# A change to a kernel

A Trainium2 kernel in raw Bass. Each change is traced through the code before it is run; then its result is given, and at the end why.

## The kernel

This version passes the check below. Parts that the changes do not touch are left out, as marked.

~~~python
# ... lines 1 to 3 stand in the diff
import concourse.bass as bass
from concourse import mybir
F32 = mybir.dt.float32
BF16 = mybir.dt.bfloat16
U32 = mybir.dt.uint32
ALU = mybir.AluOpType
ACT = mybir.ActivationFunctionType
AX = mybir.AxisListType
P = 128
D = 256
KD = D // P
NB, S = 8, 256
T = NB * S
NT = T // P
BLK = 512
NBLK = T // BLK
TPB = BLK // P
LN_EPS = 1e-5
NH, HD, TAPS = 16, 128, 4
# ... lines 23 to 35 stand in the diff
NP = NB // 2
NM = 3
# ... lines 38 to 44 left out
FC = -(-TOP1 * F1 // P)
# ... lines 46 to 58 left out
def build(nc, a, out):
    with ExitStack() as ctx:
        def sb(name, shape, dt=F32):
            return ctx.enter_context(nc.sbuf_tensor(name, shape, dt))
        def sem(name):
            return ctx.enter_context(nc.semaphore(name))
        banks = [ctx.enter_context(nc.psum_tensor(f"banks{p}", [P, 2, 512], F32)) for p in range(4)]
        bank = [banks[i // 2][:, i % 2, :] for i in range(8)]
        X = sb("X", [P, NT, D])
        xnT = sb("xnT", [P, KD, T])
        ident = sb("ident", [P, P])
        identb = sb("identb", [P, P], BF16)
        ln_st = sb("ln_st", [P, NT, 6])
        ln_mv = sb("ln_mv", [P, NT, 2])
        ln_ve = sb("ln_ve", [P, NT])
        ln_rs = sb("ln_rs", [P, NT])
        ln_row = sb("ln_row", [P, 2, TPB, D])
        half_neg = sb("half_neg", [P, 64])
        half_pos = sb("half_pos", [P, 64])
        wbr = sb("wbr", [P, KD, NH + E0])
        bias0 = sb("bias0", [P, E0])
        lt4 = sb("lt4", [P, 4, 4])
        lt8 = sb("lt8", [P, 8, 8])
        sig0 = sb("sig0", [P, NT, NH + E0])
# ... lines 83 to 86 left out
        owner = sb("owner", [P, TOP1, FC])
        gw1 = sb("gw1", [P, KD, E1])
        lt6 = sb("lt6", [1, E1, E1])
        iota6 = sb("iota6", [1, E1])
# ... lines 91 to 100 left out
        tidf = sb("tidf", [1, NB, TOP1])
        tid = sb("tid", [1, NB, TOP1], mybir.dt.int32)
# ... lines 103 to 121 stand in the diff
            return ectx.enter_context(nc.sbuf_tensor(name, shape, dt))
        r_sfc = esb("r_sfc", [P, NT, 8])
        r_gs = esb("r_gs", [P, NT, 4])
        r_gt = esb("r_gt", [P, NT, 64])
        r_eq = esb("r_eq", [P, NT, 64])
        r_rank = esb("r_rank", [P, NT, 8])
# ... lines 128 to 156 stand in the diff
        nraw = asb("nraw", [P, 2, TPB])
        sqq = asb("sqq", [P, NBLK, BLK])
        nsum = asb("nsum", [P, 2, TPB])
# ... lines 160 to 163 left out
        Gk = asb("Gk", [P, NBLK, 2, NC, P])
        Gq = asb("Gq", [P, NBLK, 2, 3, P])
# ... lines 166 to 173 stand in the diff
        Rm = asb("Rm", [P, 2, P])
        Wu = asb("Wu", [P, 1, NC, 2, P], BF16)
        Wd = asb("Wd", [P, 1, NC, 2, P])
        Osq = asb("Osq", [P, TILES, P])
        OT = asb("OT", [P, TILES, P])
# ... lines 179 to 184 stand in the diff
        def both_strips(b, size):
            v = MM[:, b].rearrange("p a i t -> p (a i t)")
# ... lines 187 to 192 left out
        FILL = 2
# ... lines 194 to 297 left out
        pool_root, pool_mask, pool_b0, pool_gl, pool_rm, pool_osum, pool_orms, pool_x = (sem(n) for n in (
# ... lines 299 to 313 left out
        def _(sp):
            for g in range(NBLK):
# ... lines 316 to 328 stand in the diff
                need(sp, pe_solve, 12 * (u.n - NBLK) + 11)
                sp.dma_start(MM[:, u.b].rearrange("p a i t -> p (a i t)"), a["eye8"]).then_inc(w_eye[u.b], 16)
            def load_head(h):
                load_identity(Unit(NBLK * h, 0, h))
                need(sp, pe_proj, 3 * NBLK * h - 1)
                sp.dma_start(hw[:, :, KEY:QRY + 1], a["hw"][bass.ds(h, 1), :, :, KEY:QRY + 1].rearrange("o p k t c -> p (o k) t c")).then_inc(w_kq, 16)
                need(sp, dve_conv, 9 * NBLK * h - 3)
                sp.dma_start(hc[:], a["hc"][bass.ds(h, 1), :, KEY:QRY + 1].rearrange("o p t c -> p (o t) c")).then_inc(w_kqtaps, 16)
                need(sp, pe_proj, 3 * NBLK * h)
                sp.dma_start(hw[:, :, VAL:], a["hw"][bass.ds(h, 1), :, :, VAL:].rearrange("o p k t c -> p (o k) t c")).then_inc(w_v, 16)
                need(sp, dve_conv, 9 * NBLK * h)
                sp.dma_start(hcv[:], a["hc"][bass.ds(h, 1), :, VAL:].rearrange("o p t c -> p (o t) c")).then_inc(w_vtaps, 16)
                for b in range(1, NBLK):
                    load_identity(Unit(NBLK * h + b, b, h))
# ... lines 343 to 348 stand in the diff
                if b < FB:
                    sp.wait_ge(t_outp, FIRST)
                else:
                    sp.wait_ge(f_down, b - FB + 1)
                par, loaded = b % FB, f_ew[b % FB]
                for k in range(TOP1):
                    e = sp.value_load(tid[0:1, b:b + 1, k:k + 1].rearrange("p b k -> p (b k)"), min_val=0, max_val=E1 - 1)
                    sp.dma_start(w1c[:, par, :, k * F1:(k + 1) * F1], a["ew1"][bass.ds(e, 1)].rearrange("o p k n -> p (o k) n")).then_inc(loaded, 16)
                    at = 0
                    while at < F1:
                        m, row = divmod(k * F1 + at, P)
                        n = min(F1 - at, P - row)
                        sp.dma_start(w2c[row:row + n, par, m, :], a["ew2"][bass.ds(e, 1), at:at + n].rearrange("o f n -> (o f) n")).then_inc(loaded, 16)
                        at += n
                    sp.dma_start(w2c[FL + k:FL + k + 1, par, FC - 1, 0:D], a["eb2"][bass.ds(e, 1)]).then_inc(loaded, 16)
            def store(b):
                sp.wait_ge(f_res, b + 1)
                sp.dma_start(out.rearrange("(t p) d -> p t d", p=P)[:, 2 * b:2 * b + 2, :], X[:, 2 * b:2 * b + 2, :]).then_inc(s_out, 16)
            sp.wait_ge(*f_idx)
# ... lines 368 to 374 left out
            sp.wait_ge(s_out, 16 * NB)
        @block.tensor
        def _(pe):
            def ln_turn(g):
                pe.wait_ge(ln_rows, g + 1)
                pe.wait_ge(ln_kept0, g + 1)
# ... lines 381 to 387 stand in the diff
                if g == 1:
                    pe.wait_ge((ln_kept0, ln_kept1)[kk], NBLK + 3)
# ... lines 390 to 393 left out
                last.then_inc(ln_turned, 1)
            def rate_logits(p):
                pe.wait_ge(ln_kept0, NBLK + p + 3)
                pe.wait_ge(ln_kept1, NBLK + p + 3)
                for c in range(NCH):
                    o = (c * NP + p) * 6
                    for kk in range(KD):
                        last = pe.matmul(bank[1][:, o:o + 6], xnT[:, kk, (c * NP + p) * P:(c * NP + p + 1) * P], wlr[:, kk, :],
                                         start=(kk == 0), stop=(kk == KD - 1))
# ... lines 403 to 410 stand in the diff
            pe.wait_ge(ln_kept1, NBLK + 2)
# ... lines 412 to 452 stand in the diff
                        pe.wait_ge(w_kq if t == QRY else w_v, 16 * u.h + 16)
# ... lines 454 to 577 left out
            def period(h, j):
                u0, u1, u2, u3, u4 = units(h, j)
                do(invert, u2, 7)
                do(gram_second, u1)
                do(invert, u2, 8)
                do(first_solve, u3, 1)
                do(project, u0, QRY, 0)
                do(times_gram, u3, 1, 0)
                do(project, u0, QRY, 1)
                do(invert, u2, 9)
                do(correct, u3, 1, 0)
                do(project, u0, KEY, 0)
                do(invert, u2, 10)
                do(times_gram, u3, 1, 1)
                do(project, u0, KEY, 1)
                do(invert, u2, 11)
                do(correct, u3, 1, 1)
                do(gram_queries, u1)
                do(invert, u2, 12)
                do(invert, u1, 0)
                do(outputs, u3)
                do(invert, u1, 1)
                do(turn_values, u1)
                do(first_solve, u2, 0)
                do(invert, u1, 2)
                do(project, u0, VAL, 0)
                do(times_gram, u2, 0, 0)
                do(invert, u1, 3)
                do(project, u0, VAL, 1)
                do(invert, u1, 4)
                do(correct, u2, 0, 0)
                do(sums, u3)
                do(times_gram, u2, 0, 1)
                do(invert, u1, 5)
                do(project_out, u3, 0)
                do(invert, u1, 6)
                do(correct, u2, 0, 1)
                do(project_out, u3, 1)
                do(carry, u2)
                do(gram_keys, u0)
# ... lines 618 to 952 left out
            down(6)
            down(7)
# ... lines 955 to 961 stand in the diff
                    last = act.activation(turned_place(1, kk, g)[:, b], turned_from(1, kk, g)[:, b], ACT.Copy,
                                          accum_out=xsum[:, kk, 2 * g + b:2 * g + b + 1])
                last.then_inc((ln_kept0, ln_kept1)[kk], 1)
            for g in range(NBLK):
# ... lines 966 to 981 stand in the diff
                act.wait_ge(pe_proj, 3 * u.n + NTH[t] + 1)
                act.activation(cv[:, t, :], PROJ[t][:], ACT.Copy, scale=taps_of(t)[:, TAPS - 1:TAPS]).then_inc(act_tap0, 1)
            def silu(u, t):
                act.wait_ge(dve_conv, 9 * u.n + 3 * NTH[t] + 3)
                act.activation(raw[:, u.b % 2, t, :], cv[:, t, :], ACT.Silu).then_inc(act_silu, 1)
            def square_queries(u):
                act.wait_ge(act_silu, 3 * u.n + 1)
                act.activation(sqq[:, u.b], raw[:, u.b % 2, QRY, :], ACT.Square, scale=Q_SCALE ** 0.5).then_inc(act_sqq, 1)
            def cross_keys(u):
                act.wait_ge(dve_gk, 2 * u.n + 1)
                for s in range(2):
                    last = act.activation(KX[:, u.b % 2, s, :], bank[7][:, s * S + P:(s + 1) * S], ACT.Copy,
                                          scale=ksc[:, u.b % 2, s * NC:s * NC + 1])
                last.then_inc(act_kx, 1)
            def second_queries(u):
                act.wait_ge(dve_gk, 2 * u.n + 2)
                for s in range(2):
                    last = act.activation(Gq[:, u.b, s, 2, :], bank[6][:, s * S + P:(s + 1) * S], ACT.Copy,
                                          scale=ksc[:, u.b % 2, s * NC + 1:s * NC + 2])
                last.then_inc(act_gq1, 1)
            def first_queries(u):
                act.wait_ge(pe_gram, 4 * u.n + 3)
                for s in range(2):
                    last = act.activation(Gq[:, u.b, s, 0:2, :].rearrange("p c t -> p (c t)"), bank[7][:, s * S:(s + 1) * S], ACT.Copy,
                                          scale=ksc[:, u.b % 2, s * NC:s * NC + 1])
                last.then_inc(act_gq0, 1)
            def keep_values(u):
                act.wait_ge(pe_gram, 4 * u.n + 4)
                act.wait_ge(pool_root, u.n + 1)
                for c in range(NC):
                    for s in range(2):
                        last = act.activation(bv[:, u.b % 2, c, s, :], bank[6][:, (c * 2 + s) * P:(c * 2 + s + 1) * P], ACT.Copy,
                                              scale=kn[:, u.b % 2, s * NC + c:s * NC + c + 1])
# ... lines 1015 to 1049 left out
            def period(h, j):
                u0, u1, u2, u3, u4 = units(h, j)
                do(square_queries, u2)
                do(invert, u2, 4)
                do(silu, u1, VAL)
                do(keep_first, u3, 1)
                do(invert, u2, 5)
                do(tap0, u0, QRY)
                do(cross_keys, u1)
                do(gram_half, u1)
                do(invert, u2, 6)
                do(tap0, u0, KEY)
                do(second_queries, u1)
                do(finish_inverse, u2)
                do(first_queries, u1)
                do(invert, u1, 1)
                do(keep_first, u2, 0)
                do(square_output, u3)
                do(keep_output, u3)
                do(invert, u1, 2)
                do(keep_values, u1)
                do(tap0, u0, VAL)
                do(silu, u0, QRY)
                do(mean_squares, u3)
                do(invert, u1, 3)
                do(silu, u0, KEY)
                do(scaled_rows, u3, 0)
                do(scaled_rows, u3, 1)
# ... lines 1078 to 1303 left out
            gelu(7)
            keep_turned(x15)
# ... lines 1306 to 1313 stand in the diff
                    dve.wait_ge(pool_x, 2 * (UNITS - NBLK + g) + 2)
                for t in tiles:
# ... lines 1316 to 1321 left out
                dve.wait_ge(ln_aggr, k + 1)
                dve.tensor_scalar(ln_ve[:, g * TPB:(g + 1) * TPB], ln_mv[:, g * TPB:(g + 1) * TPB, 1], LN_EPS, None, ALU.add)\
# ... lines 1324 to 1332 stand in the diff
                dve.wait_ge(ln_turned, g + 3)
                dve.tensor_copy(turned_place(0, 1, g), turned_from(0, 1, g)).then_inc(ln_kept1, 1)
# ... lines 1335 to 1342 left out
            dve.wait_ge(*s_sig)
            steps = 0
            def step(ins):
                nonlocal steps
                steps += 1
                ins.then_inc(rt, 1)
                dve.wait_ge(rt, steps)
# ... lines 1350 to 1364 left out
            ranks(r_gs[:], 4, lt4)
            step(dve.tensor_scalar(r_gs[:], r_rank[:, :, 0:4], 2.0, None, ALU.is_lt))
# ... lines 1367 to 1401 stand in the diff
                else:
# ... lines 1403 to 1405 left out
                dve.scalar_tensor_tensor(o, y, taps_of(t)[:, TAPS - 1 - i:TAPS - i], o, ALU.mult, ALU.add).then_inc(dve_conv, 1)
# ... lines 1407 to 1429 left out
            def invert(u, lv):
# ... lines 1431 to 1435 left out
                dst = both_strips(u.b, size)
# ... lines 1437 to 1444 left out
            def refine(u, c, r):
                dve.wait_ge(pe_solve, 12 * u.n + 6 * c + 2 * r + 3)
                w, before = (v[:, 0, c].rearrange("p s t -> p (s t)") for v in (Wd, Wu if r == 0 else Wd))
# ... lines 1448 to 1455 left out
            def period(h, j):
                u0, u1, u2, u3, u4 = units(h, j)
                do(tap, u1, QRY, 2)
                do(invert, u2, 0)
                do(tap, u1, QRY, 3)
                do(tap, u1, KEY, 1)
                do(invert, u2, 1)
                do(tap, u1, KEY, 2)
                do(residual, u3, 0, 0)
                do(tap, u1, KEY, 3)
                do(refine, u3, 0, 0)
                do(invert, u2, 2)
                do(tap, u1, VAL, 1)
                do(residual, u3, 0, 1)
                do(tap, u1, VAL, 2)
                do(refine, u3, 0, 1)
                do(invert, u2, 3)
                do(tap, u1, VAL, 3)
                do(second_rhs, u3)
                do(key_sums, u1, 0)
                do(second_rhs_half, u3)
                do(key_sums, u1, 1)
                do(key_norms, u1)
                do(invert, u2, 4)
                do(key_inverse, u1)
                do(key_scales, u1)
                do(residual, u3, 1, 0)
                do(gram, u1, 0)
                do(refine, u3, 1, 0)
                do(gram, u1, 1)
                do(invert, u2, 5)
                do(residual, u3, 1, 1)
                do(tap, u0, QRY, 1)
                do(refine, u3, 1, 1)
# ... lines 1490 to 1824 left out
            add_results(6)
# ... lines 1826 to 1831 stand in the diff
            pool.wait_ge(*s_half)
            def norm_root(g, n):
                pool.wait_ge(ln_var, g + n * NBLK + 1)
                pool.tensor_tensor(ln_rs[:, g * TPB:(g + 1) * TPB], ln_ve[:, g * TPB:(g + 1) * TPB], half_neg[:, 0:TPB], ALU.pow)\
# ... lines 1836 to 1844 stand in the diff
                v = Osq[:].rearrange("p i t -> p (i t)")
                pool.tensor_tensor(v, v, sqq[:, u.b], ALU.add).then_inc(pool_osum, 1)
            def root(u):
                pool.wait_ge(dve_scale, 3 * u.n + 1)
                pool.tensor_tensor(kn[:, u.b % 2], nsum[:, u.b % 2], half_pos[:, 0:TPB], ALU.pow).then_inc(pool_root, 1)
            def mask(u):
# ... lines 1851 to 1853 left out
                pool.tensor_tensor(g, g, gmask[:, P:].unsqueeze(1).unsqueeze(1).to_broadcast([P, 2, 2, P]), ALU.mult).then_inc(pool_mask, 1)
            def first_rhs(u):
                pool.wait_ge(act_bv, u.n + 1)
                pool.sem_inc(waited, 1)
# ... lines 1858 to 1868 left out
            def inverse_rms(u):
                pool.wait_ge(act_mean, u.n + 1)
                pool.tensor_tensor(oinv[:, u.b % 2], orr[:, u.b % 2], half_neg[:, 0:TILES], ALU.pow).then_inc(pool_orms, 1)
            def add_rows(u, s):
                pool.wait_ge(act_y, 2 * u.n + s + 1)
                xs = X[:, u.b * TPB + s * NC:u.b * TPB + (s + 1) * NC, :]
                pool.tensor_tensor(xs, xs, yrow[:, s], ALU.add).then_inc(pool_x, 1)
            def period(h, j):
                u0, u1, u2, u3, u4 = units(h, j)
                do(add_squares, u3)
                do(rhs_minus, u2, 0, 1)
                do(inverse_rms, u3)
                do(add_rows, u3, 0)
                do(add_rows, u3, 1)
                do(rhs_minus, u2, 1, 0)
                do(first_rhs, u1)
                do(mask, u2)
                do(rhs_minus, u2, 1, 1)
                do(root, u0)
# ... lines 1888 to 1899 stand in the diff
            add_squares(u)
# ... lines 1901 to 1930 left out
            def root_weights(u, s):
                at = slice(8 * s, 8 + 4 * s)
# ... lines 1933 to 1997 left out
def layout(w):
    f = np.float32
    bf = mybir.dt.np(BF16)
    def by_k(wt):
        return np.ascontiguousarray(wt.reshape(-1, P, wt.shape[1]).transpose(1, 0, 2))
    def padded(v, n):
        return np.concatenate([v, np.zeros((n - v.shape[0],) + v.shape[1:], v.dtype)], 0)
# ... lines 2005 to 2008 left out
    i["wbr"] = by_k(np.concatenate([w["L0_attn_Wb"].T, w["L0_ffn_router_weight"].T], 1))
    i["bias0"] = np.broadcast_to(w["L0_ffn_e_score_correction_bias"][None], (P, E0))
# ... lines 2011 to 2021 stand in the diff
    i["hc"] = taps.transpose(1, 2, 0, 3)
    i["ho"] = w["L0_attn_Wo"].reshape(D, NH, HD).transpose(1, 2, 0)
# ... lines 2024 to 2040 left out
    rows = np.arange(FC * P).reshape(FC, P).T
# ... lines 2042 to 2054 left out
~~~

## The check

Each version is built for the chip and then run in the instruction-level simulator with its race detector on. The run must end, and the outputs must be finite and agree with the reference within bounds. A version can fail by a data race, a semaphore race, a deadlock, NaN or inf, wrong values, a read of memory that it has not written, or a refusal by the build. The simulator fills memory that was never written with NaN and refuses most reads of bytes that still belong to an earlier tile. The race detector takes semaphore waits and drains, with what follows from them, as order. Queue order serves between TensorE's matmuls and transposes, except in the row-tile case below; on another engine it does not order a compute instruction's write after an earlier compute instruction's read, whatever the distance. It also counts as data races, when nothing orders them, two engines on one PSUM bank and 32-partition quadrant, reads included; two matmuls from different row tiles of one tiling mode into one bank and quadrant; and two Pool instructions in which different Q7 cores both read or both write the same 16 partitions, the cores being counted from each operand's start partition. A wait on an engine's compute instruction covers its earlier compute instructions. Most reads of SBUF or PSUM bytes last written under another tensor's name are refused, padding included.

## Change 1, to the kernel above

~~~diff
--- before.py
+++ after.py
@@ -1,3 +1,4 @@
+import itertools
 from collections import namedtuple
 from contextlib import ExitStack
 import numpy as np
@@ -23,13 +24,19 @@
 RMS_EPS, L2_EPS = 1e-5, 1e-6
 LEVELS = [1, 2, 4, 8, 16, 32, 64]
 E0, F0, NG0 = 8, 176, 4
-ROUTED = E0 * F0
 FSH = 2 * F0
-FF0 = ROUTED + FSH
-FT0 = -(-FF0 // P)
-FTR = ROUTED // P
+FH0 = F0 // 2
+SROWS = [min(P, FSH - f) for f in range(0, FSH, P)]
+FS0 = len(SROWS)
+TOP0 = 2
+ROW = D + 16
+TILES0 = TOP0 * T // P + E0 - 1
+TG, XBUF, YBUF, GBUF = 3, 3, 2, 3
+GROUPS = TILES0 // TG
+assert GROUPS * TG == TILES0
 SCALE0 = 2.5
-ROUTING_STEPS = 25
+MASK_STEPS = 15
+ROUTING_STEPS = MASK_STEPS + 6 + 4 + 9 + 4
 START_NORM_STEPS = ROUTING_STEPS + 2
 H1, CH = 2, 64
 NCH = S // CH
@@ -103,19 +110,23 @@
         s_x = sem("x_loaded")
         s_const = sem("constants_loaded")
         pe_once, dve_once, act_once, pool_once = sem("pe_once"), sem("dve_once"), sem("act_once"), sem("pool_once")
-        s_logits, s_cwturn, t_lrz, f_gate, f_wbk = ((pe_once, n + 1) for n in range(5))
+        s_logits, s_counts, s_places, t_lrz, f_gate, f_wbk = ((pe_once, n + 1) for n in range(6))
         t_w0, f_gatek, t_lrc, f_idx, f_wb, f_wcat = ((dve_once, n + 1) for n in range(6))
-        s_sig, s_cwT, t_plain = ((act_once, n + 1) for n in range(3))
+        s_sig, s_spread, t_plain = ((act_once, n + 1) for n in range(3))
         s_half, a_eye, t_half, t_init, f_bias = ((pool_once, n + 1) for n in range(5))
         waited = sem("waited")
         ln_stats, ln_aggr, ln_var, ln_rstd = sem("ln_stats"), sem("ln_aggr"), sem("ln_var"), sem("ln_rstd")
         ln_rows, ln_turned = sem("ln_rows"), sem("ln_turned")
         ln_kept0, ln_kept1 = sem("ln_kept0"), sem("ln_kept1")
         rt = sem("small_steps")
-        moe_w = sem("moe_weights")
-        m_gate, m_up, m_cw = sem("moe_gate"), sem("moe_up"), sem("moe_cw")
-        m_silu, m_h, m_prod = sem("moe_silu"), sem("moe_h"), sem("moe_prod")
-        m_down, m_added = sem("moe_down"), sem("moe_added")
+        moe_w, e_w = sem("shared_weights"), sem("expert_weights")
+        m_gate, m_up, m_silu, m_h, m_down, m_added = (sem("shared_" + n) for n in "gate up silu h down added".split())
+        e_zero, e_slots, e_ids, e_first, e_sent, e_second = (sem("e_" + n) for n in "zeroed slots tile_experts first_sent first_weights_gone second_sent".split())
+        e_x = [sem(f"e_rows{g}") for g in range(XBUF)]
+        e_xt, e_xk, e_gu, e_sg, e_h, e_ht, e_hk, e_dn, e_y = (sem("e_" + n) for n in "x_turned x_kept gate_up silu h h_turned h_kept down y".split())
+        e_stored = [sem(f"e_stored{g}") for g in range(YBUF)]
+        e_got = [sem(f"e_gathered{g}") for g in range(GBUF)]
+        e_yadd = sem("e_rows_added")
         s_out = sem("stored")
         ectx = ExitStack()
         def esb(name, shape, dt=F32):
@@ -128,29 +139,36 @@
         r_mask = esb("r_mask", [P, NT, 8])
         r_w = esb("r_w", [P, NT, 8])
         r_den = esb("r_den", [P, NT])
-        cw3 = esb("cw3", [P, NT, 3, E0], BF16)
-        wg = esb("wg", [P, KD, FT0 * P])
-        wu = esb("wu", [P, KD, FT0 * P])
-        wd = esb("wd", [P, FT0, D])
-        esel = esb("esel", [3 * E0, ROUTED], BF16)
-        sg0 = esb("sg0", [P, 2, BLK])
-        pr0 = esb("pr0", [P, 2, BLK])
-        hT0 = esb("hT0", [P, FT0, BLK])
-        cwT = esb("cwT", [3 * E0, T], BF16)
+        r_slot = esb("r_slot", [P, NT, E0])
+        r_tiles = esb("r_tiles", [P, E0])
+        r_base = esb("r_base", [P, E0])
+        r_end = esb("r_end", [P, E0])
+        slotf = esb("slotf", [P, NT, TOP0])
+        w1st = esb("w1st", [P, NT])
+        tilef = esb("tilef", [1, TILES0])
+        moec = esb("moec", [P, 2 * P + E0 + NT + TILES0 + 1])
+        counts = esb("counts", [P, P])
+        zeros = esb("zeros", [P, TG, ROW])
+        xnr = esb("xnr", [P, NT, ROW])
+        wsg = esb("wsg", [P, KD, FSH])
+        wsu = esb("wsu", [P, KD, FSH])
+        wsd = esb("wsd", [P, FS0, D])
+        sg0 = esb("sg0", [P, 3, BLK])
+        hT0 = esb("hT0", [P, 2, FS0, BLK])
+        xs = esb("xs", [P, XBUF, TG, ROW])
+        xT = esb("xT", [P, 3, KD, P])
+        sge = esb("sge", [P, 2, F0])
+        he = esb("he", [P, 2, F0])
+        heT = esb("heT", [FH0, 2, 2, P])
         ectx.close()
+        tri, cross, per_e, edges, tile_no, ones_col = (moec[:, n:m] for n, m in itertools.pairwise(itertools.accumulate((0, P, P, E0, NT, TILES0, 1))))
+        slot_rows = nc.dram_tensor("slot_rows", (TILES0 * P, ROW), F32, kind="Internal").ap()
+        slot_out = nc.dram_tensor("slot_out", (TILES0 * P, D), F32, kind="Internal").ap()
         actx = ExitStack()
         def asb(name, shape, dt=F32):
             return actx.enter_context(nc.sbuf_tensor(name, shape, dt))
         NC = 2
         TILES = 2 * NC
-        hw = asb("hw", [P, KD, 3, HD])
-        hc = asb("hc", [P, 2, TAPS])
-        hcv = asb("hcv", [P, 1, TAPS])
-        ho = asb("ho", [HD, D])
-        rmsw = asb("rmsw", [HD, 1])
-        gmask = asb("gmask", [P, 2 * P])
-        lmask = asb("lmask", [P, len(LEVELS), 2, P // 2], U32)
-        ones1 = asb("ones1", [P, 1])
         cv = asb("cv", [P, 3, BLK])
         raw = asb("raw", [P, 2, 3, BLK])
         junk = asb("junk", [P, NC, 2, P])
@@ -166,8 +184,6 @@
         KX = asb("KX", [P, 2, 2, P])
         Gb = asb("Gb", [P, NBLK, TILES, P], BF16)
         Gl = asb("Gl", [P, NBLK, TILES, P], BF16)
-        MM = asb("MM", [P, NBLK, 2, TILES, P], BF16)
-        T1 = asb("T1", [P, TILES, P], BF16)
         Rf = asb("Rf", [P, 2, P])
         Bc = asb("Bc", [P, 2, P], BF16)
         Rb = asb("Rb", [P, 2, P], BF16)
@@ -179,6 +195,22 @@
         yrow = asb("yrow", [P, 2, NC, D])
         orr = asb("orr", [P, 2, TILES])
         oinv = asb("oinv", [P, 2, TILES])
+        hw = asb("hw", [P, KD, 3, HD])
+        hc = asb("hc", [P, 2, TAPS])
+        hcv = asb("hcv", [P, 1, TAPS])
+        ho = asb("ho", [HD, D])
+        rmsw = asb("rmsw", [HD, 1])
+        gmask = asb("gmask", [P, 2 * P])
+        lmask = asb("lmask", [P, len(LEVELS), 2, P // 2], U32)
+        ones1 = asb("ones1", [P, 1])
+        MM = asb("MM", [P, NBLK, 2, TILES, P], BF16)
+        T1 = asb("T1", [P, TILES, P], BF16)
+        gathered = asb("gathered", [P, GBUF, D])
+        slots = asb("slots", [P, NT, TOP0], mybir.dt.int32)
+        tile_e = asb("tile_e", [1, TILES0], mybir.dt.int32)
+        wgu = asb("wgu", [P, KD, E0 * 2 * F0])
+        wde = asb("wde", [FH0, 2, E0 * D])
+        ye = asb("ye", [P, YBUF, TG, D])
         actx.close()
         def strips(flat, size, odd, n):
             return flat.rearrange("p (k two e) -> p k two e", two=2, e=size)[:, :, odd, :]
@@ -316,13 +348,17 @@
                 sp.dma_start(X[:, g * TPB:(g + 1) * TPB, :],
                              a["x"].rearrange("(t p) d -> p t d", p=P)[:, g * TPB:(g + 1) * TPB, :]).then_inc(s_x, 16)
             for dst, src in ((ident, "ident"), (wbr, "wbr"), (bias0, "bias0"), (lt4, "lt4"), (lt8, "lt8"),
-                             (identb, "identb"), (gw1, "gw1"), (lt6, "lt6"), (iota6, "iota6"), (owner, "owner")):
+                             (identb, "identb"), (gw1, "gw1"), (lt6, "lt6"), (iota6, "iota6"), (owner, "owner"), (moec, "moec")):
                 sp.dma_start(dst[:], a[src]).then_inc(s_const, 16)
-            for dst, src in ((wg, "wg"), (wu, "wu"), (wd, "wd"), (esel, "esel")):
+            for dst, src in ((wsg, "wsg"), (wsu, "wsu"), (wsd, "wsd")):
                 sp.dma_start(dst[:], a[src]).then_inc(moe_w, 16)
+            sp.wait_ge(*s_half)
+            sp.dma_start(slot_rows.rearrange("(p g t) n -> p g (t n)", p=P, t=TG),
+                         zeros[:].rearrange("p t n -> p (t n)").unsqueeze(1).to_broadcast([P, GROUPS, TG * ROW])).then_inc(e_zero, 16)
+            for dst, src in ((wgu, "wgu"), (wde, "wde")):
+                sp.dma_start(dst[:], a[src]).then_inc(e_w, 16)
             for dst, src in ((wq1[:], "wq1"), (wlr[:], "wlr"), (blr[:], "blr"), (wpj[:], "wpj"), (onw[:], "onw"), (winit, "winit")):
                 sp.dma_start(dst, a[src]).then_inc(t_const, 16)
-            sp.wait_ge(m_added, 2 * NBLK + 1)
             for dst, src in ((rmsw, "rmsw"), (gmask, "gmask"), (lmask, "lmask")):
                 sp.dma_start(dst[:], a[src]).then_inc(a_const, 16)
             def load_identity(u):
@@ -343,6 +379,21 @@
                 need(sp, pe_y, 2 * NBLK * h)
                 sp.dma_start(ho[:], a["ho"][bass.ds(h, 1)].rearrange("o p n -> p (o n)")).then_inc(w_o, 16)
             load_head(0)
+            def load_tiles(g):
+                if g >= XBUF:
+                    sp.wait_ge(e_y, TG * (g - XBUF + 1))
+                sp.dma_start(xs[:, g % XBUF], slot_rows[g * TG * P:(g + 1) * TG * P].rearrange("(t p) n -> p t n", p=P)).then_inc(e_x[g % XBUF], 16)
+            def store_tiles(g):
+                sp.wait_ge(e_y, TG * (g + 1))
+                sp.dma_start(slot_out[g * TG * P:(g + 1) * TG * P].rearrange("(t p) n -> p t n", p=P), ye[:, g % YBUF]).then_inc(e_stored[g % YBUF], 16)
+            sp.wait_ge(e_first, 16 * NT)
+            sp.wait_ge(e_second, 16 * NT)
+            for g in range(XBUF):
+                load_tiles(g)
+            for g in range(GROUPS):
+                store_tiles(g)
+                if g + XBUF < GROUPS:
+                    load_tiles(g + XBUF)
             with sp.Fori(0, NH - 1) as h:
                 load_head(h + 1)
             def load_experts(b):
@@ -381,7 +432,7 @@
                 pe.wait_ge(ln_kept1, g + 1)
                 for kk in range(KD):
                     for j in range(TPB):
-                        last = pe.transpose(bank[2 * (g % 2) + kk][:, j * P:(j + 1) * P], ln_row[:, g % 2, j, kk * P:(kk + 1) * P], ident[:])
+                        last = pe.transpose(bank[2 * (g % 2) + kk][:, j * P:(j + 1) * P], xnr[:, g * TPB + j, kk * P:(kk + 1) * P], ident[:])
                 last.then_inc(ln_turned, 1)
             def second_turn(g, kk):
                 pe.wait_ge(ln_rows, NBLK + g + 1)
@@ -403,8 +454,7 @@
                 if p == NP - 1:
                     last.then_inc(pe_once, 1)
             pe.sem_inc(ln_turned, 2)
-            pe.sem_inc(m_down, 1)
-            pe.wait_ge(s_const, 10 * 16)
+            pe.wait_ge(s_const, 11 * 16)
             for g in range(NBLK):
                 ln_turn(g)
             pe.wait_ge(ln_kept0, NBLK + 2)
@@ -412,41 +462,98 @@
             w = NH + E0
             for t in range(NT):
                 for kk in range(KD):
-                    last = pe.matmul(bank[2][:, t * w:(t + 1) * w], xnT[:, kk, t * P:(t + 1) * P], wbr[:, kk, :],
+                    last = pe.matmul(bank[7][:, t * w:(t + 1) * w], xnT[:, kk, t * P:(t + 1) * P], wbr[:, kk, :],
                                      start=(kk == 0), stop=(kk == KD - 1))
             last.then_inc(pe_once, 1)
-            pe.wait_ge(rt, ROUTING_STEPS)
-            for t in range(NT):
-                half = bank[3 + t // 8][:].bitcast(BF16)
-                last = pe.transpose(half[0:3 * E0, (t % 8) * P:(t % 8 + 1) * P],
-                                    cw3[:, t, :, :].rearrange("p a e -> p (a e)"), identb[:])
-            last.then_inc(pe_once, 1)
-            pe.wait_ge(moe_w, 4 * 16)
-            pe.wait_ge(*s_cwT)
-            with pe.Fori(0, NBLK) as b:
-                for f in range(FT0):
-                    r = f % 2
-                    pe.wait_ge(m_silu, b * FT0 + f + 1)
+            def shared_up(b):
+                for f, rows in enumerate(SROWS):
+                    n = b * FS0 + f
+                    r = n % 3
+                    if n >= 3:
+                        pe.wait_ge(m_silu, n - 2)
                     for kk in range(KD):
-                        last = pe.matmul(bank[r][:], wg[:, kk, f * P:(f + 1) * P], xnT[:, kk, bass.ds(b * BLK, BLK)],
+                        last = pe.matmul(bank[2 * r][0:rows], wsg[:, kk, f * P:f * P + rows], xnT[:, kk, b * BLK:(b + 1) * BLK],
                                          start=(kk == 0), stop=(kk == KD - 1))
                     last.then_inc(m_gate, 1)
-                    pe.wait_ge(m_h, b * FT0 + f + 1)
+                    if n >= 3:
+                        pe.wait_ge(m_h, n - 2)
                     for kk in range(KD):
-                        last = pe.matmul(bank[2 + r][:], wu[:, kk, f * P:(f + 1) * P], xnT[:, kk, bass.ds(b * BLK, BLK)],
+                        last = pe.matmul(bank[2 * r + 1][0:rows], wsu[:, kk, f * P:f * P + rows], xnT[:, kk, b * BLK:(b + 1) * BLK],
                                          start=(kk == 0), stop=(kk == KD - 1))
                     last.then_inc(m_up, 1)
-                    if f < FTR:
-                        pe.matmul(bank[4 + r][:], esel[:, f * P:(f + 1) * P], cwT[:, bass.ds(b * BLK, BLK)],
-                                  start=True, stop=True).then_inc(m_cw, 1)
-                pe.wait_ge(m_h, b * FT0 + FT0 + 2)
-                pe.wait_ge(m_added, b * 2 + 1)
+            def shared_down(b):
+                pe.wait_ge(m_h, FS0 * (b + 1))
+                if b == 0:
+                    pe.wait_ge(e_slots, 1)
                 for t in range(TPB):
-                    for f in range(FT0):
-                        last = pe.matmul(bank[6 + t // 2][:, (t % 2) * D:(t % 2 + 1) * D], hT0[:, f, t * P:(t + 1) * P],
-                                         wd[:, f, :], start=(f == 0), stop=(f == FT0 - 1))
+                    if b and t % 2 == 0:
+                        pe.wait_ge(m_added, 2 * (b - 1) + t // 2 + 1)
+                    for f, rows in enumerate(SROWS):
+                        last = pe.matmul(bank[6 + t // 2][:, (t % 2) * D:(t % 2 + 1) * D], hT0[0:rows, b % 2, f, t * P:(t + 1) * P],
+                                         wsd[0:rows, f, :], start=(f == 0), stop=(f == FS0 - 1))
                     if t % 2:
                         last.then_inc(m_down, 1)
+            chosen = r_mask[:].rearrange("p t e -> p (t e)")
+            pe.wait_ge(moe_w, 3 * 16)
+            shared_up(0)
+            pe.wait_ge(rt, MASK_STEPS)
+            pe.matmul(bank[6][:, 0:1], chosen, ones_col, start=True, stop=True).then_inc(pe_once, 1)
+            pe.wait_ge(*s_spread)
+            pe.matmul(bank[6][:, P:2 * P], tri, chosen, start=True, stop=False)
+            pe.matmul(bank[6][:, P:2 * P], counts[:], cross, start=False, stop=True)
+            pe.matmul(bank[6][:, 2 * P:2 * P + E0], counts[:], per_e, start=True, stop=True).then_inc(pe_once, 1)
+            shared_up(1)
+            shared_down(0)
+            for b in range(2, NBLK):
+                shared_up(b)
+                shared_down(b - 1)
+            shared_down(NBLK - 1)
+            pe.wait_ge(e_ids, 1)
+            pe.wait_ge(e_w, 2 * 16)
+            def turn_x(j):
+                g = j // TG
+                if j % TG == 0:
+                    pe.wait_ge(e_x[g % XBUF], 16 * (g // XBUF + 1))
+                if j >= 2:
+                    pe.wait_ge(e_xk, j - 1)
+                for kk in range(KD):
+                    last = pe.transpose(bank[j % 2][:, kk * P:(kk + 1) * P], xs[:, g % XBUF, j % TG, kk * P:(kk + 1) * P], ident[:])
+                last.then_inc(e_xt, 1)
+            def expert_up(j, e):
+                pe.wait_ge(e_xk, j + 1)
+                if j >= 2:
+                    pe.wait_ge(e_h, j - 1)
+                for kk in range(KD):
+                    last = pe.matmul(bank[2 + j % 2][:, 0:2 * F0], xT[:, j % 3, kk, :], wgu[:, kk, bass.ds(e * (2 * F0), 2 * F0)],
+                                     start=(kk == 0), stop=(kk == KD - 1))
+                last.then_inc(e_gu, 1)
+            def turn_h(j):
+                pe.wait_ge(e_h, j + 1)
+                if j >= 2:
+                    pe.wait_ge(e_hk, j - 1)
+                for i in range(2):
+                    last = pe.transpose(bank[4 + j % 2][0:FH0, i * P:(i + 1) * P], he[:, j % 2, i * FH0:(i + 1) * FH0], ident[:])
+                last.then_inc(e_ht, 1)
+            def expert_down(j, e):
+                pe.wait_ge(e_hk, j + 1)
+                if j >= 2:
+                    pe.wait_ge(e_y, j - 1)
+                else:
+                    pe.wait_ge(m_added, 2 * NBLK)
+                for i in range(2):
+                    last = pe.matmul(bank[6 + j % 2][:, 0:D], heT[:, j % 2, i, :], wde[:, i, bass.ds(e * D, D)], start=(i == 0), stop=(i == 1))
+                last.then_inc(e_dn, 1)
+            experts = {}
+            for n in range(TILES0 + 3):
+                if n < TILES0:
+                    turn_x(n)
+                    experts[n] = pe.value_load(tile_e[0:1, n:n + 1], min_val=0, max_val=E0 - 1)
+                if 0 <= n - 1 < TILES0:
+                    expert_up(n - 1, experts[n - 1])
+                if 0 <= n - 2 < TILES0:
+                    turn_h(n - 2)
+                if 0 <= n - 3:
+                    expert_down(n - 3, experts.pop(n - 3))
             def project(u, t, kk):
                 if kk == 0:
                     if u.b == 0 and t != KEY:
@@ -955,7 +1062,6 @@
         @block.scalar
         def _(act):
             act.sem_inc(ln_kept0, 2)
-            act.sem_inc(m_silu, 2)
             def second_keep(g, kk):
                 act.wait_ge(ln_turned, NBLK + 2 * g + kk + 3)
                 for b in range(2):
@@ -966,16 +1072,42 @@
                 act.wait_ge(ln_turned, g + 3)
                 act.activation(turned_place(0, 0, g), turned_from(0, 0, g), ACT.Copy).then_inc(ln_kept0, 1)
             act.wait_ge(*s_logits)
-            act.activation(sig0[:].rearrange("p t e -> p (t e)"), bank[2][:, 0:NT * (NH + E0)], ACT.Sigmoid).then_inc(act_once, 1)
-            act.wait_ge(*s_cwturn)
-            for i in range(2):
-                last = act.activation(cwT[:, i * 1024:(i + 1) * 1024], bank[3 + i][:].bitcast(BF16)[0:3 * E0, :], ACT.Copy)
-            last.then_inc(act_once, 1)
-            with act.Fori(0, NBLK) as b:
-                for f in range(FT0):
-                    act.wait_ge(m_gate, b * FT0 + f + 1)
-                    act.wait_ge(m_h, b * FT0 + f + 1)
-                    act.activation(sg0[:, f % 2, :], bank[f % 2][:], ACT.Silu).then_inc(m_silu, 1)
+            act.activation(sig0[:].rearrange("p t e -> p (t e)"), bank[7][:, 0:NT * (NH + E0)], ACT.Sigmoid).then_inc(act_once, 1)
+            def shared_silu(n):
+                rows = SROWS[n % FS0]
+                act.wait_ge(m_gate, n + 1)
+                if n >= 3:
+                    act.wait_ge(m_h, n - 2)
+                act.activation(sg0[0:rows, n % 3, :], bank[2 * (n % 3)][0:rows], ACT.Silu).then_inc(m_silu, 1)
+            for n in range(3):
+                shared_silu(n)
+            act.wait_ge(*s_counts)
+            act.activation(counts[:], bank[6][:, 0:1].to_broadcast([P, P]), ACT.Copy).then_inc(act_once, 1)
+            for n in range(3, NBLK * FS0):
+                shared_silu(n)
+            def keep_x(j):
+                act.wait_ge(e_xt, j + 1)
+                if j >= 3:
+                    act.wait_ge(e_gu, j - 2)
+                act.activation(xT[:, j % 3].rearrange("p k t -> p (k t)"), bank[j % 2][:, 0:D], ACT.Copy).then_inc(e_xk, 1)
+            def expert_silu(j):
+                act.wait_ge(e_gu, j + 1)
+                if j >= 2:
+                    act.wait_ge(e_h, j - 1)
+                act.activation(sge[:, j % 2, :], bank[2 + j % 2][:, 0:F0], ACT.Silu).then_inc(e_sg, 1)
+            def weigh_y(j):
+                g = j // TG
+                act.wait_ge(e_dn, j + 1)
+                if g >= YBUF and j % TG == 0:
+                    act.wait_ge(e_stored[g % YBUF], 16 * (g // YBUF))
+                act.activation(ye[:, g % YBUF, j % TG, :], bank[6 + j % 2][:, 0:D], ACT.Copy, scale=xs[:, g % XBUF, j % TG, D:D + 1]).then_inc(e_y, 1)
+            for n in range(TILES0 + 3):
+                if n < TILES0:
+                    keep_x(n)
+                if 0 <= n - 1 < TILES0:
+                    expert_silu(n - 1)
+                if 0 <= n - 3:
+                    weigh_y(n - 3)
             def tap0(u, t):
                 if u.b == 0 and t != KEY:
                     act.wait_ge(w_kqtaps if t == QRY else w_vtaps, 16 * u.h + 16)
@@ -1306,8 +1438,6 @@
         @block.vector
         def _(dve):
             dve.sem_inc(ln_kept1, 2)
-            dve.sem_inc(m_h, 2)
-            dve.sem_inc(m_added, 1)
             def norm_stats(g, n):
                 k, tiles = g + n * NBLK, range(g * TPB, (g + 1) * TPB)
                 if n == 1:
@@ -1324,9 +1454,10 @@
                    .then_inc(ln_var, 1)
             def norm_rows(g, n):
                 dve.wait_ge(ln_rstd, g + n * NBLK + 1)
-                dve.wait_ge(ln_turned, g + 1 if n == 0 else NBLK + 2 + 2 * max(g - 1, 0))
+                if n == 1:
+                    dve.wait_ge(ln_turned, NBLK + 2 + 2 * max(g - 1, 0))
                 for t in range(g * TPB, (g + 1) * TPB):
-                    last = dve.tensor_scalar(ln_row[:, g % 2, t % TPB, :], X[:, t, :], ln_mv[:, t, 0:1], ln_rs[:, t:t + 1],
+                    last = dve.tensor_scalar(xnr[:, t, 0:D] if n == 0 else ln_row[:, g % 2, t % TPB, :], X[:, t, :], ln_mv[:, t, 0:1], ln_rs[:, t:t + 1],
                                              ALU.subtract, ALU.mult)
                 last.then_inc(ln_rows, 1)
             def keep(g):
@@ -1367,35 +1498,74 @@
             step(dve.tensor_tensor(r_mask[:].rearrange("p t (g e) -> p t g e", e=2), pairs,
                                    r_gs[:].unsqueeze(3).to_broadcast([P, NT, 4, 2]), ALU.mult))
             ranks(r_mask[:], 8, lt8)
+            step(dve.tensor_scalar(r_mask[:], r_rank[:], 2.0, None, ALU.is_lt))
+            assert steps == MASK_STEPS
             step(dve.scalar_tensor_tensor(r_w[:], r_rank[:], 2.0, s8, ALU.is_lt, ALU.mult))
             step(dve.tensor_reduce(r_den[:], r_w[:], AX.X, ALU.add))
             step(dve.tensor_scalar(r_den[:], r_den[:], 1e-20, None, ALU.add))
             step(dve.reciprocal(r_den[:], r_den[:]))
             step(dve.tensor_tensor(r_w[:], r_w[:], r_den[:].unsqueeze(2).to_broadcast([P, NT, E0]), ALU.mult))
             step(dve.tensor_scalar(r_w[:], r_w[:], SCALE0, None, ALU.mult))
-            for part in range(3):
-                if part:
-                    step(dve.tensor_tensor(r_w[:], r_w[:], cw3[:, :, part - 1, :], ALU.subtract))
-                step(dve.tensor_copy(cw3[:, :, part, :], r_w[:]))
+            of_rank = r_gt[:, :, 0:E0]
+            for k in range(TOP0):
+                step(dve.scalar_tensor_tensor(of_rank, r_rank[:], float(k), r_w[:], ALU.is_equal, ALU.mult))
+                step(dve.tensor_reduce(w1st[:] if k else xnr[:, :, D], of_rank, AX.X, ALU.add))
+            dve.wait_ge(*s_places)
+            total = bank[6][:, 2 * P:2 * P + E0]
+            over_edge = r_eq[:, 0:E0, 0:NT]
+            before = r_eq[:, 0:E0, 0:E0]
+            step(dve.tensor_tensor(over_edge, total.unsqueeze(2).to_broadcast([P, E0, NT]), edges.unsqueeze(1).to_broadcast([P, E0, NT]), ALU.is_gt))
+            step(dve.tensor_reduce(r_tiles[:], over_edge, AX.X, ALU.add))
+            step(dve.tensor_tensor(before, lt8[:], r_tiles[:].unsqueeze(1).to_broadcast([P, E0, E0]), ALU.mult))
+            step(dve.tensor_reduce(r_base[:], before, AX.X, ALU.add))
+            step(dve.scalar_tensor_tensor(r_slot[:], r_base[:].unsqueeze(1).to_broadcast([P, NT, E0]), float(P),
+                                          bank[6][:, P:2 * P].rearrange("p (t e) -> p t e", e=E0), ALU.mult, ALU.add))
+            for k in range(TOP0):
+                step(dve.scalar_tensor_tensor(of_rank, r_rank[:], float(k), r_slot[:], ALU.is_equal, ALU.mult))
+                step(dve.tensor_reduce(slotf[:, :, k], of_rank, AX.X, ALU.add))
+            dve.tensor_copy(slots[:], slotf[:]).then_inc(e_slots, 1)
+            past = r_gt[0:1].rearrange("p t e -> p (t e)")[:, 0:TILES0 * E0].rearrange("p (j e) -> p j e", e=E0)
+            step(dve.tensor_tensor(r_end[:], r_base[:], r_tiles[:], ALU.add))
+            step(dve.tensor_tensor(past, tile_no[0:1].unsqueeze(2).to_broadcast([1, TILES0, E0]), r_end[0:1].unsqueeze(1).to_broadcast([1, TILES0, E0]), ALU.is_ge))
+            step(dve.tensor_reduce(tilef[:], past, AX.X, ALU.add))
+            step(dve.tensor_scalar(tilef[:], tilef[:], E0 - 1.0, None, ALU.min))
+            dve.tensor_copy(tile_e[:], tilef[:]).then_inc(e_ids, 1)
             assert steps == ROUTING_STEPS
-            with dve.Fori(0, NBLK) as b:
-                for f in range(FT0):
-                    n = b * FT0 + f
-                    dve.wait_ge(m_silu, n + 3)
+            def shared_h(b):
+                if b >= 2:
+                    dve.wait_ge(m_down, 2 * (b - 1))
+                for f, rows in enumerate(SROWS):
+                    n = b * FS0 + f
+                    dve.wait_ge(m_silu, n + 1)
                     dve.wait_ge(m_up, n + 1)
-                    if f == 0:
-                        dve.wait_ge(m_down, b * 2 + 1)
-                    if f < FTR:
-                        dve.tensor_tensor(pr0[:, f % 2, :], bank[2 + f % 2][:], sg0[:, f % 2, :], ALU.mult).then_inc(m_prod, 1)
-                        dve.wait_ge(m_prod, b * FTR + f + 1)
-                        dve.wait_ge(m_cw, b * FTR + f + 1)
-                        dve.tensor_tensor(hT0[:, f, :], bank[4 + f % 2][:], pr0[:, f % 2, :], ALU.mult).then_inc(m_h, 1)
-                    else:
-                        dve.tensor_tensor(hT0[:, f, :], bank[2 + f % 2][:], sg0[:, f % 2, :], ALU.mult).then_inc(m_h, 1)
+                    dve.tensor_tensor(hT0[0:rows, b % 2, f, :], bank[2 * (n % 3) + 1][0:rows], sg0[0:rows, n % 3, :], ALU.mult).then_inc(m_h, 1)
+            def shared_add(b):
                 for i in range(2):
-                    dve.wait_ge(m_down, b * 2 + i + 2)
-                    xs = X[:, bass.ds(b * TPB + 2 * i, 2), :].rearrange("p t d -> p (t d)")
-                    dve.tensor_tensor(xs, xs, bank[6 + i][:], ALU.add).then_inc(m_added, 1)
+                    dve.wait_ge(m_down, 2 * b + i + 1)
+                    xr = X[:, b * TPB + 2 * i:b * TPB + 2 * i + 2, :].rearrange("p t d -> p (t d)")
+                    dve.tensor_tensor(xr, xr, bank[6 + i], ALU.add).then_inc(m_added, 1)
+            shared_h(0)
+            shared_h(1)
+            shared_add(0)
+            for b in range(2, NBLK):
+                shared_h(b)
+                shared_add(b - 1)
+            shared_add(NBLK - 1)
+            def expert_h(j):
+                dve.wait_ge(e_sg, j + 1)
+                if j >= 2:
+                    dve.wait_ge(e_ht, j - 1)
+                dve.tensor_tensor(he[:, j % 2, :], bank[2 + j % 2][:, F0:2 * F0], sge[:, j % 2, :], ALU.mult).then_inc(e_h, 1)
+            def keep_h(j):
+                dve.wait_ge(e_ht, j + 1)
+                if j >= 2:
+                    dve.wait_ge(e_dn, j - 1)
+                dve.tensor_copy(heT[:, j % 2].rearrange("p i t -> p (i t)"), bank[4 + j % 2][0:FH0, 0:2 * P]).then_inc(e_hk, 1)
+            for n in range(TILES0 + 2):
+                if 0 <= n - 1 < TILES0:
+                    expert_h(n - 1)
+                if 0 <= n - 2:
+                    keep_h(n - 2)
             def tap(u, t, i):
                 if i == 1:
                     dve.wait_ge(act_tap0, 3 * u.n + NTH[t] + 1)
@@ -1826,6 +1996,7 @@
             add_results(7)
         @block.gpsimd
         def _(pool):
+            pool.memset(zeros[:], 0.0)
             pool.memset(half_pos[:], 0.5)
             pool.memset(ones_row[:], 1.0)
             pool.memset(half_neg[:], -0.5).then_inc(pool_once, 1)
@@ -1836,9 +2007,31 @@
                     .then_inc(ln_rstd, 1)
             for g in range(NBLK):
                 norm_root(g, 0)
-            pool.wait_ge(m_added, 2 * NBLK + 1)
+            pool.memset(xnr[:, :, D + 1:], 0.0)
             pool.memset(ones1[:], 1.0)
             pool.memset(T1[:], 0.0).then_inc(pool_once, 1)
+            def send(t, k):
+                at = bass.IndirectOffsetOnAxis(ap=slots[:, t, k:k + 1], axis=0)
+                pool.indirect_dma_start(out=slot_rows, out_offset=at, in_=xnr[:, t, :], in_offset=None).then_inc((e_first, e_second)[k], 16)
+            pool.wait_ge(e_zero, 16)
+            pool.wait_ge(e_slots, 1)
+            for t in range(NT):
+                send(t, 0)
+            pool.wait_ge(e_first, 16 * NT)
+            pool.tensor_copy(xnr[:, :, D], w1st[:]).then_inc(e_sent, 1)
+            pool.wait_ge(e_sent, 1)
+            for t in range(NT):
+                send(t, 1)
+            def fetch(i):
+                k, t = divmod(i, NT)
+                if i >= GBUF:
+                    pool.wait_ge(e_yadd, i - GBUF + 1)
+                at = bass.IndirectOffsetOnAxis(ap=slots[:, t, k:k + 1], axis=0)
+                pool.indirect_dma_start(out=gathered[:, i % GBUF], out_offset=None, in_=slot_out, in_offset=at).then_inc(e_got[i % GBUF], 16)
+            def add_fetched(i):
+                t = i % NT
+                pool.wait_ge(e_got[i % GBUF], 16 * (i // GBUF + 1))
+                pool.tensor_tensor(X[:, t, :], X[:, t, :], gathered[:, i % GBUF], ALU.add).then_inc(e_yadd, 1)
             def add_squares(u):
                 pool.wait_ge(act_osq, u.n + 1)
                 pool.wait_ge(act_sqq, u.n + 1)
@@ -1888,12 +2081,22 @@
                 do(gram_rest, u1)
                 do(rhs_minus, u1, 0, 0)
             pool.wait_ge(a_const, 3 * 16)
-            for h in range(FILL):
+            pool.wait_ge(m_added, 2 * NBLK)
+            MERGE = 9
+            for h in range(MERGE):
                 for j in range(NBLK):
+                    i = h * NBLK + j - 1
                     period(h, j)
-            with pool.Fori(0, NH - FILL) as h:
+                    if i == 0:
+                        for n in range(YBUF):
+                            pool.wait_ge(e_stored[n], 16 * len(range(n, GROUPS, YBUF)))
+                    if 0 <= i < TOP0 * NT:
+                        fetch(i)
+                    if 0 <= i - 1 < TOP0 * NT:
+                        add_fetched(i - 1)
+            with pool.Fori(0, NH - MERGE) as h:
                 for j in range(NBLK):
-                    period(h + FILL, j)
+                    period(h + MERGE, j)
             for j in range(3 - 1):
                 period(NH, j)
             u = Unit(UNITS - 1, NBLK - 1, NH - 1)
@@ -2011,11 +2214,15 @@
     for n in (4, 8):
         r = np.arange(n)
         i[f"lt{n}"] = np.broadcast_to((r[None, :] < r[:, None]).astype(f)[None], (P, n, n))
-    i["wg"] = by_k(padded(np.concatenate([w["L0_ffn_gate_w"].reshape(ROUTED, D), w["L0_ffn_shared_gate_w"]], 0), FT0 * P).T)
-    i["wu"] = by_k(padded(np.concatenate([w["L0_ffn_up_w"].reshape(ROUTED, D), w["L0_ffn_shared_up_w"]], 0), FT0 * P).T)
-    i["wd"] = by_k(padded(np.concatenate([w["L0_ffn_down_w"].transpose(0, 2, 1).reshape(ROUTED, D),
-                                          w["L0_ffn_shared_down_w"].T], 0), FT0 * P))
-    i["esel"] = (np.arange(3 * E0)[:, None] % E0 == np.arange(ROUTED)[None, :] // F0).astype(bf)
+    i["wsg"] = by_k(w["L0_ffn_shared_gate_w"].T)
+    i["wsu"] = by_k(w["L0_ffn_shared_up_w"].T)
+    i["wsd"] = by_k(padded(w["L0_ffn_shared_down_w"].T, FS0 * P))
+    i["wgu"] = by_k(np.concatenate([w["L0_ffn_gate_w"], w["L0_ffn_up_w"]], 1).reshape(E0 * 2 * F0, D).T)
+    i["wde"] = w["L0_ffn_down_w"].transpose(2, 0, 1).reshape(2, FH0, E0 * D).transpose(1, 0, 2)
+    te = np.arange(NT * E0)
+    parts = [np.triu(np.ones((P, P)), 1), (te[:, None] % E0 == te[None, :] % E0) & (te[:, None] // E0 < te[None, :] // E0),
+             te[:, None] % E0 == np.arange(E0)[None, :], np.tile(P * np.arange(NT), (P, 1)), np.tile(np.arange(TILES0), (P, 1)), np.ones((P, 1))]
+    i["moec"] = np.concatenate([v.astype(f) for v in parts], 1)
     qkv = np.stack([w["L0_attn_Wk"], w["L0_attn_Wq"], w["L0_attn_Wv"]]).reshape(3, NH, HD, KD, P)
     i["hw"] = qkv.transpose(1, 4, 3, 0, 2)
     taps = np.stack([w["L0_attn_conv_k"], w["L0_attn_conv_q"], w["L0_attn_conv_v"]]).reshape(3, NH, HD, TAPS)
~~~

### Trace

1. Hunks in order.
   - Constants: `TILES0 = 39`, `TG, XBUF, YBUF, GBUF = 3, 3, 2, 3`, `GROUPS = 13`, `ROUTING_STEPS = 38`.
   - Semaphores: `pe_once` gains a step. The `m_*` set is rebuilt, and the `e_*` set is new.
   - Buffers: `ectx` gets the routing, shared and expert tensors. In `actx`, `hw`…`T1` move behind `oinv`, followed by `gathered`, `slots`, `tile_e`, `wgu`, `wde`, `ye`. DRAM `slot_rows` and `slot_out` are new.
   - SP: `moec`, shared weights, zeroing, expert weights, tile loads and stores. The `m_added` wait before `a_const` goes.
   - PE: logits move to bank 7, counts and places use bank 6, then shared blocks on banks 0 to 7 and a four-stage expert pipeline.
   - ACT and DVE: matching stages.
   - Pool: `zeros` and `xnr` memsets, scatters, gathers, and X adds merged into nine heads.
   - Host: new layouts.

2. Routing steps. The old total of 25 ended with 6 weight steps and 5 copy steps, so 14 came before them. One added mask step gives `MASK_STEPS = 15`. Then 6 weight, 4 rank, 5 plus 4 slot and 4 tile-id steps make 38, so the assert holds. `pe_once` goes 1 logits, 2 counts, 3 places. `act_once` still gets 1 and 2.

3. Is the slot arithmetic right? The first matmul gives counts per (t,e) on partitions, and ACT spreads them over 128 columns. `tri` with k<m counts earlier partitions, and `cross` adds earlier t of the same e. Totals against edges 0,128,…,1920 give the ceiling in tiles. At most 32+7 = 39 tiles are needed, which is `TILES0`. Each chosen pair of token and expert gets its own place by these counts, so indices within one DMA are unique.

4. Bank 6: ACT reads column 0 after `s_counts`, and PE rewrites only after `s_spread`. The accumulating pair at P:2P finishes before the `per_e` start flag clears the bank's bits, so no partial sum is lost. `shared_down(0)` waits on `e_slots`, which follows DVE's last read of the bank. Bank 7's sigmoid is read by DVE before that same point.

5. Shared pipeline: rows are 128, 128, 96. n=0..2 use banks 0/1, 2/3, 4/5. n=3 waits for `m_silu` 1 and `m_h` 1. Does DVE reach `shared_h(0)`? It needs `s_places`, which PE issues before `shared_up(1)`, so no cycle forms. At b=2 DVE waits for `m_down` 2, from `shared_down(0)`, already issued. At the last, `shared_down(3)` waits for `m_h` 12. Bank 6/7 rewrites wait for `m_added`.

6. Expert pipeline. For j=0,1,2: x banks 0,1,0; `turn_x(2)` waits `e_xk` 1. `keep_x(3)` reuses xT slot 0 after `e_gu` 1. `expert_down(0)` waits for `m_added` 8, and `expert_down(38)` waits for `e_y` 37. DVE's read of the gate/up bank follows ACT's read through `e_sg`. `keep_h(j)` waits for `e_dn` j-1 before reusing heT. Shapes: K=88 for both `heT` and `wde`, N=256; gate/up N=352 fits a bank.

7. Group slots: `load_tiles(3)` waits for `e_y` 3, so both the PE reads and the ACT scale reads of group 0 are done. `weigh_y` for group 2 waits for `e_stored[0]` 16, from `store_tiles(0)`, which needs only `e_y` 3. The last group 12 waits for 96. Final counts are 7 and 6 stores, which Pool's `range(n, GROUPS, YBUF)` gives.

8. SBUF overlay. `ectx` sums to about 78,844 bytes. The shown `actx` names before `hw` sum to 73,856; lines 160 to 163 are left out and must hold `kn`, `ksc` and `bv` among others. Whether `hw` starts past `heT` cannot be settled from printed lines. The total space cannot be formed either.

9. Does the merged X update on Pool collide with `add_rows`? At n=3, `add_rows` of unit 0 touches tiles 0..3, then `add_fetched(1)` touches tile 1. Between them stands `rhs_minus(u2,1,1)`, whose VectorE producer follows a correction consuming `rhs_minus(u2,1,0)`, issued after `add_rows`. Those wait lines are left out, but that data chain would cover it. In the other direction, `inverse_rms` waits for `act_mean`, downstream of `add_squares`. `fetch(i)` waits for `e_yadd` i-2, freeing slot i%3. All 32 finish at n=33, inside 36 periods.

10. Who writes `xnr` before the scatter? DVE writes 0:D and column D, covered by `e_slots`. Columns D+1..D+15 come from Pool: `pool.memset(xnr[:, :, D + 1:], 0.0)`. Then `ones1` and `T1` are set, the last with `.then_inc(pool_once, 1)`. The scatter reads `in_=xnr[:, t, :]`, all 272 columns. Pool waits only `e_zero` and `e_slots`.

11. Does either wait reach that memset? `e_zero` comes from SP, which waited on `s_half`, `pool_once` value 1, before this memset. `e_slots` comes from DVE, whose Pool dependency is `ln_rstd`, issued by `norm_root` ahead of the memset. The next Pool increment after it is `a_eye`, `pool_once` 2. Could a hidden routing-time wait read `a_eye`? The passing code raised it only after Pool's `m_added` wait at the end of the old MoE, so an earlier waiter would have deadlocked there. No path closes it.

12. Could queue order serve? The Trainium skill's GPSIMD reference says consecutive Pool instructions are no barrier between Q7 cores, and that reading another core's output needs a semaphore wait. The scatter's descriptors are made by a pair of cores while the memset spans all eight, and data movement is on DMA engines. By contrast, the column-D copy has `e_sent` waited before the second scatters, and `half_neg` has `s_half`. The pad has neither. Two intervening memsets make the bytes land early in practice, so a value fault is improbable; an unordered write and DMA read is what the detector would see, if it gives no credit to issue order.

13. `zeros` is memset before `half_neg`, and SP waits on `s_half`, which covers it. DRAM: scatters follow the zero fill, loads follow both scatter totals, and gathers follow all stores.

14. Weighing: arithmetic, banks, counts and group slots hold. The one access with no ordering line is the Pool memset of `xnr` pads against the first `send(t, 0)` reads. Forecast: a data race reported there, tempered by a possible credit for a distant read after write on one queue; the unseen `actx` lines and the total space remain lesser risks.

Verdict before the run: it fails with a data race (chance of passing: 45 in 100).

### Result

The version failed with a data race.

~~~text
RaceCondition: Single-core race (core 0)
READ(xnr) without proper synchronization with prior op WRITE(xnr) which is Pool instruction #14, but this READ is only synchronized with Pool instructions through #13. The current op is SDMA packets on SWDGE queue 0 (qPoolDynamic) engines 0,1,2,3,4,5,6,7,8,9,10,11,12,13,14,15 (#0 on engine 0).
Prior Instruction I-14047 :  PL Memset out=[dt.float32@xnr_set+257:[[4352, 128], [272, 16], [1, 15]]] mode=Const constant=0 
Current Instruction I-14054 :  PL DMACopy out=[dt.float32@slot_rows_set:[[272, 4992], [1, 272]]] in=[dt.float32@xnr_set:[[4352, 128], [1, 272]], dt.int32@slots_set:[[32, 128], [1, 1]], R[Pool_last_index_14052]] queue=qPoolDynamic mode=Copy oob_is_err=True cce_op=AluOpType.bypass single_packet=False ant_dge_precooked=False  update:S[e_first_sent]+=16
~~~

## Trying a fix

Steps 10 to 12 found this fault. Pool instruction #14 is `pool.memset(xnr[:, :, D + 1:], 0.0)`, start 257, runs of 15; the SWDGE read is `send(t, 0)`, synchronized only through #13. The waits on `e_zero` and `e_slots` miss it; `a_eye`, raised by the later `T1` memset, covers it.

~~~diff
--- before.py
+++ after.py
@@ -2014,4 +2014,5 @@
                 at = bass.IndirectOffsetOnAxis(ap=slots[:, t, k:k + 1], axis=0)
                 pool.indirect_dma_start(out=slot_rows, out_offset=at, in_=xnr[:, t, :], in_offset=None).then_inc((e_first, e_second)[k], 16)
+            pool.wait_ge(*a_eye)
             pool.wait_ge(e_zero, 16)
             pool.wait_ge(e_slots, 1)
~~~

`a_eye` is `pool_once` 2, raised by the `T1` memset already issued ahead of the wait, so no cycle forms and no count changes. Its completion covers the pad memset before every scatter. No space is added. Later stages were hidden by this stop: scatters into `slot_rows` whose printed output spans all 4992 rows, the overlay of the attention buffers, and the merged X adds, which rest partly on left-out waits. Chance of passing: 72 in 100.

The patched version read memory that it had not written, or went out of bounds.

~~~text
RuntimeError: Attempt to read data for sbuf tensor hw (id: 97) accessed memory that's potentially conflicting with
  - heT (line 133, 
~~~

### A second try, on top of the first

The run no longer reports the first fault, the race on `xnr`; another that it hid now shows. The message, cut after `heT (line 133,`, says a read of `hw` (id 97) touches bytes that `heT` may own. Both stacks start at one base. `ectx` ends with `heT` at 78,844 bytes; the printed `actx` names before `hw` sum to 73,856, and the left-out lines evidently add less than 4,988. `load_head(0)` fills `hw` before the experts; `keep_h` then overwrites it with `heT`. The change's order of tensors causes this. `hw` needs a later start. `gathered`, 3,072 bytes, is first written after every `e_stored`, when `heT` is dead. Placed before `hw`, it puts `hw` at 76,928 plus the left-out names, likely at least 2,112 with `bv`, `kn` and `ksc`.

~~~diff
--- before.py
+++ after.py
@@ -196,4 +196,5 @@
         orr = asb("orr", [P, 2, TILES])
         oinv = asb("oinv", [P, 2, TILES])
+        gathered = asb("gathered", [P, GBUF, D])
         hw = asb("hw", [P, KD, 3, HD])
         hc = asb("hc", [P, 2, TAPS])
@@ -206,5 +207,4 @@
         MM = asb("MM", [P, NBLK, 2, TILES, P], BF16)
         T1 = asb("T1", [P, TILES, P], BF16)
-        gathered = asb("gathered", [P, GBUF, D])
         slots = asb("slots", [P, NT, TOP0], mybir.dt.int32)
         tile_e = asb("tile_e", [1, TILES0], mybir.dt.int32)
~~~

The move keeps the total space and shifts `hw` through `T1` by 3,072 bytes, past `heT` if the left-out names hold at least about 1,920 bytes. `gathered` may now share bytes with `heT` or `he`, whose last uses precede the final stores, for which Pool waits before `fetch(0)`. The experts ran without a reported race ahead of this stop. The left-out sizes and the merged X adds remain the risks. Chance of passing: 80 in 100.

The patched version passed the check.

The run confirms that both patches together pass the check; the patched version was not run on a chip. Each cures its fault: `hw` now starts past `heT`, and the scatters follow the padding memset. The move gives up nothing of the change and adds no wait; the first patch also orders the scatters after the memsets of `ones1` and `T1`, which they do not need. The sizes of `bv`, `kn` and `ksc` were a guess at left-out lines, which the pass supports but does not measure.

## Why change 1 failed

For the first fault the deciding rule is the check's: order comes from semaphore waits and drains, and issue order on Pool does not put a DMA's read after a memset. Before the change no line protected this pair, because neither `xnr` nor the scatters existed.

For the second the rule is the check's refusal of bytes last written under another tensor's name. Tensors whose stacks reuse the same bytes need lifetimes that do not cross, and a semaphore cannot restore data that has been overwritten. Before the change SP waited for `m_added` at `2 * NBLK + 1` ahead of `a_const` and `load_head(0)`, so the attention weights arrived after the old experts had finished. The change removes that wait, and then only placement keeps early weights apart from expert buffers.

Whether on a chip stale padding could reach `slot_rows` is not settled here. The code uses only columns `0:D`, in `turn_x`, and `D:D + 1`, in `weigh_y`, so the results would not change (not run).

The trace in hindsight. The forecast of a data race was right. Steps 10 and 11 decided it, and the result settles step 12's doubt about credit for issue order: none is given.

Recounted and correct: 38 routing steps, 39 tiles, 78,844 and 73,856 bytes, waits of 96 on group 12, 7 and 6 stores, 32 fetches ending at n=33.

Step 8 left the overlay open and named the right pair, `hw` and `heT`; the second run showed a fault exactly there, hidden by the first. Step 9 rested on left-out `rhs_minus` waits, and the patched version passed with the merged X adds unchanged. Step 12's "land early in practice" is a guess, not run; it missed that no compute instruction uses those columns.

To carry over. When a DMA takes a whole row whose parts are written by compute instructions of different engines, follow a semaphore wait or a drain back to the writer of each part, padding included, and check that the compute instruction that carries the increment, or the drain, comes at or after that write even when the writer's own queue issues the DMA. When a change loads a tensor earlier, also check that no tensor of another stack that shares its bytes is still in use at the load, or is written between the load and the last read of the loaded data.
